# A change to a kernel

A Trainium2 kernel in raw Bass. Each change is traced through the code before it is run; then its result is given, and at the end why.

## The inputs

The reference program's inputs, by name, type and shape:

~~~text
x: float32 [16, 64, 256]
ctx_1024: float32 [16, 1601, 256]
mask_BxS2_bk0: bool [16, 1601]
L0_xattn_g1: float32 [256]
L0_xattn_b1: float32 [256]
L0_xattn_g2: float32 [256]
L0_xattn_b2: float32 [256]
L0_xattn_Wq: float32 [256, 1024]
L0_xattn_Wkv: float32 [256, 2048]
L0_xattn_Wout: float32 [1024, 256]
L0_attn_W_q: float32 [256, 256]
L0_attn_b_q: float32 [256]
L0_attn_W_k: float32 [256, 256]
L0_attn_b_k: float32 [256]
L0_attn_W_v: float32 [256, 256]
L0_attn_b_v: float32 [256]
L0_attn_W_o: float32 [256, 256]
L0_attn_b_o: float32 [256]
L0_ffn_w1: float32 [4, 256, 1024]
L0_ffn_b1: float32 [4, 1024]
L0_ffn_w2: float32 [4, 1024, 256]
L0_ffn_b2: float32 [4, 256]
L0_ffn_wr: float32 [256, 4]
L0_ffn_br: float32 [4]
~~~

## The kernel

This version passes the check below. Parts that the changes do not touch are left out, as marked.

~~~python
from contextlib import ExitStack
import numpy as np
import concourse.bass as bass
from concourse import mybir
ALU = mybir.AluOpType
ACT = mybir.ActivationFunctionType
AX = mybir.AxisListType
F32 = mybir.dt.float32
F32R = mybir.dt.float32r
BF16 = mybir.dt.bfloat16
U8 = mybir.dt.uint8
P = 128
B, L, D = 16, 64, 256
N = 1601
KD = D // P
# ... lines 16 to 18 left out
E4, HID = 4, 1024
HT = HID // P
ROWS = B * L
RT = ROWS // P
CH = 13
# ... lines 24 to 118 left out
class Batch:
    def __init__(self, off, turn=None):
        self.off, self.turn = off, turn
    def lin(self, k, c):
        n = self.off * k + c
        return n if self.turn is None else self.turn * k + n
    def use(self, e):
        if self.turn is None and self.off == 0:
            return USE0[e]
        return self.lin(NUSE, NUSE0 - NUSE + (USE_END if self.off == B else USE)[e])
    def bank(self, e):
        if self.turn is None and self.off == 0:
            return USE0[e] % 2
        return (NUSE0 + (USE_END if self.off == B else USE)[e]) % 2
    def least(self, k, c):
        return self.off * k + c
def wait(eng, sem, batch, k, c):
    assert batch.turn is None or batch.least(k, c) > 0
    if batch.least(k, c) > 0:
        eng.wait_ge(sem, batch.lin(k, c))
# ... lines 139 to 154 left out
def split_pair(pe, out, weights, moving, first, last):
    for n, (a, b) in enumerate(HL3):
        mm = pe.matmul(out, weights(a), moving(b), start=first and n == 0, stop=last and n == 2)
    return mm
class Link:
    def __init__(self, eng, sem, n, each, before):
        self.eng, self.sem, self.n, self.each, self.k = eng, sem, n, each, before
    def __call__(self, ins):
        self.k += 1
        ins.then_inc(self.sem, 1)
        self.eng.wait_ge(self.sem, self.n.lin(self.each, self.k))
class Context:
    def __init__(self, nc, ins, lat_scratch, q_scratch, W, ctx):
        def sb(name, shape, dt):
            return ctx.enter_context(nc.sbuf_tensor(name, shape, dt))
        def sem(name):
            return ctx.enter_context(nc.semaphore(name))
        self.W, self.rows, self.mask = W, ins["ctx"], ins["mask"]
        self.lat_scratch, self.q_scratch = lat_scratch, q_scratch
# ... lines 174 to 196 left out
    def load_rows(self, sp, n, index, g):
# ... lines 198 to 203 left out
        else:
            sp.dma_start(self.raw[L:P, 12, :], self.rows[index, TAIL:LAST, :]).then_inc(self.rows_in[3], 16)
            sp.dma_start(self.raw[0:L, 12, :], self.lat_scratch[index]).then_inc(self.rows_in[3], 16)
    def load_centre(self, sp, n, index):
        wait(sp, self.keys_done, n, 4, 0)
        wait(sp, self.k_full, n, 8, 0)
        sp.dma_start(self.raw[:, 13, :], self.rows[index, LAST, :].partition_broadcast(P)).then_inc(self.rows_in[4], 16)
# ... lines 211 to 214 left out
    def q_block_low(self, dve, n, queries):
        W = self.W
# ... lines 217 to 228 left out
    def q_block_high(self, act, n, queries):
        for h in range(2):
            s = slice(h * L, h * L + L)
            act.activation(self.W["qblk"][s, :, 0, s], queries[s, :, :], ACT.Copy).then_inc(self.qblk_high, 1)
    def mask_bias(self, pool, n):
        bias, mask8 = self.W["bias"], self.mask8
# ... lines 235 to 240 left out
    def deviations(self, pool, n, part):
# ... lines 242 to 244 left out
        link = Link(pool, self.pool_step, n, 18, 9 * part)
# ... lines 246 to 256 left out
        pool.tensor_tensor(self.shift[:, cols], self.rstd[:, cols], negmean, ALU.mult).then_inc(self.rstd_done, 1)
    def centre_key(self, eng, n):
        link = Link(eng, self.centre_step, n, 7, 0)
        wait(eng, self.norm_done, n, 14, 1)
        wait(eng, self.k_full, n, 8, 0)
        link(eng.tensor_tensor(self.xn0[:, :], self.raw[:, 13, :], self.W["g1"][:, :], ALU.mult))
        link(eng.tensor_tensor(self.xn0[:, :], self.xn0[:, :], self.W["b1"][:, :], ALU.add))
    def centre(self, eng, n, g):
        raw, g1 = self.raw, self.W["g1"]
        link = Link(eng, self.centre_step, n, 7, 2 + g)
        if g < 3:
            wait(eng, self.norm_done, n, 14, 4 * g + 5)
            rows = raw[:, 4 * g:4 * g + 4, :]
            link(eng.tensor_tensor(rows, rows, raw[:, 13:14, :].to_broadcast([P, 4, D]), ALU.subtract))
            eng.tensor_tensor(rows, rows, g1[:, :].unsqueeze(1).to_broadcast([P, 4, D]), ALU.mult
                              ).then_inc(self.keys_done, 1)
            return
        wait(eng, self.norm_done, n, 14, 14)
        wait(eng, self.keys_done, n, 4, 3)
        link(eng.tensor_tensor(raw[L:P, 12, :], raw[L:P, 12, :], raw[L:P, 13, :], ALU.subtract))
        link(eng.tensor_tensor(raw[L:P, 12, :], raw[L:P, 12, :], g1[L:P, :], ALU.mult))
        eng.tensor_tensor(raw[0:L, 12, :], raw[0:L, 12, :], self.xn0[0:L, :], ALU.subtract).then_inc(self.keys_done, 1)
        wait(eng, self.keys_done, n, 4, 4)
    def prepare(self, pool, n):
        self.deviations(pool, n, 0)
        self.centre_key(pool, n)
        self.centre(pool, n, 0)
# ... lines 284 to 294 stand in the diff
    wraw = sb("wraw", [P, 3, 2 * INNER], F32)
    wq = sb("wq", [P, KD, 2, INNER], F32R)
    qstage = sb("qstage", [P, B, PAIRS, L], F32)
    g2 = sb("g2", [P, D], F32)
    b2 = sb("b2", [P, D], F32)
    stats = sb("stats0", [P, RT, 6], F32)
    mv = sb("mv", [P, RT, 2], F32)
# ... lines 302 to 306 left out
    bank = [ctx.enter_context(nc.psum_tensor(f"bank0_{n}", [P, 512], F32)) for n in range(4)]
# ... lines 308 to 333 left out
    def _(sp):
        sp.dma_start(x[:, :, :], ins["x"].rearrange("(t p) d -> p t d", p=P)).then_inc(x_in, 16)
        sp.dma_start(g2[:, :], ins["g2"].partition_broadcast(P)).then_inc(g2_in, 16)
        sp.dma_start(b2[:, :], ins["b2x"].partition_broadcast(P)).then_inc(g2_in, 16)
# ... lines 338 to 342 left out
        sp.dma_start(W["g1"][:, :], ins["g1"].partition_broadcast(P)).then_inc(g1_in, 16)
        sp.dma_start(W["b1"][:, :], ins["b1x"].partition_broadcast(P)).then_inc(g1_in, 16)
        sp.dma_start(F.mask8[:, :], F.mask[0, :].partition_broadcast(P)).then_inc(F.mask_in, 16)
# ... lines 346 to 348 left out
        sp.dma_start(F.lat_scratch.rearrange("(t b) l d -> (b l) t d", b=2), lat[:, :, :]).then_inc(lat_out, 16)
# ... lines 350 to 359 left out
    def _(pool):
        chain = [0]
        def link(ins):
            chain[0] += 1
            ins.then_inc(pool0, 1)
            pool.wait_ge(pool0, chain[0])
# ... lines 366 to 377 left out
        pool.tensor_tensor(rboth[:, :], rstd1[:, :], rstd2[:, :], ALU.mult).then_inc(rboth_done, 1)
# ... lines 379 to 387 left out
    def _(dve):
# ... lines 389 to 395 left out
        for t in range(RT):
            dve.wait_ge(mv_done, t + 1)
            dve.scalar_tensor_tensor(out=lat[:, t, :], in0=x[:, t, :], scalar=mv[:, t, 0:1], in1=g2[:, :],
                                     op0=ALU.subtract, op1=ALU.mult).then_inc(scaled, 1)
        dve.wait_ge(rboth_done, 1)
        for t in range(RT):
            dve.wait_ge(scaled, t + 1)
            dve.scalar_tensor_tensor(out=lat[:, t, :], in0=lat[:, t, :], scalar=rboth[:, t:t + 1], in1=b2[:, :],
                                     op0=ALU.mult, op1=ALU.add).then_inc(lat_done, 1)
        for n in range(4):
            dve.wait_ge(high_done, n + 1)
            k, half = n % 2, n // 2
# ... lines 408 to 415 left out
        for g in range(4):
            F.centre(dve, first, g)
            if g in (0, 3):
# ... lines 419 to 421 left out
                dve.tensor_tensor(to[:, :, 1, :], src, to[:, :, 0, :].bitcast(F32), ALU.subtract).then_inc(wl_done, 1)
    @block.scalar
    def _(act):
        act.wait_ge(w_in[0], 16)
        act.activation(splits[0][1][:, :, 0, :], splits[0][0], ACT.Copy).then_inc(wh_done, 1)
        for n in range(4):
            act.wait_ge(bank_full, n + 1)
            k, half = n % 2, n // 2
            act.activation(latT[:, k, 0, half * 512:half * 512 + 512], bank[n][:, :], ACT.Copy).then_inc(high_done, 1)
        between = {5: (13, 0, 1), 6: (2, 3), 7: (4, 5), 8: (6, 7), 9: (8, 9), 10: (10, 11), 11: (12,)}
        for n in range(16):
            t, a = n // 4, 2 * (n % 4)
            act.wait_ge(bank_full, 5 + n)
            act.activation(qstage[:, 4 * t:4 * t + 4, a:a + 2, :].rearrange("p b a l -> p a b l"),
                           bank[n % 4][:, :].rearrange("p (a b l) -> p a b l", a=2, l=L),
                           ACT.Copy, scale=DX ** -0.5).then_inc(q_done, 1)
# ... lines 438 to 443 left out
            if n in (4, 15):
                m = 1 if n == 4 else 2
                act.wait_ge(w_in[m], 16)
                act.activation(splits[m][1][:, :, 0, :], splits[m][0], ACT.Copy).then_inc(wh_done, 1)
    @block.tensor
    def _(pe):
        pe.wait_ge(ident_done, 1)
        for n in range(4):
            k, half = n % 2, n // 2
            pe.wait_ge(lat_done, 4 * half + 4)
            for t in range(4):
                mm = pe.transpose(bank[n][:, t * P:(t + 1) * P], lat[:, 4 * half + t, k * P:(k + 1) * P], W["ident"][:, :])
            mm.then_inc(bank_full, 1)
        pe.wait_ge(wql_done, KD)
        for n in range(16):
# ... lines 459 to 464 left out
            for half in range(2):
                pair = 2 * (n % 4) + half
                for k in range(KD):
                    mm = split_pair(pe, bank[n % 4][:, half * 256:(half + 1) * 256],
                                    lambda q: wq[:, k, q, pair * P:(pair + 1) * P],
                                    lambda q: latT[:, k, q, t * 256:(t + 1) * 256], k == 0, k == KD - 1)
            mm.then_inc(bank_full, 1)
# ... lines 472 to 478 stand in the diff
    def ps(name):
        return ctx.enter_context(nc.psum_tensor(name, [P, 512], F32))
    def sem(name):
        return ctx.enter_context(nc.semaphore(name))
    raw, xn0, q_in, mask_in, val_done, score_out = F.raw, F.xn0, F.q_in, F.mask_in, F.val_done, F.score_out
    keys_done, mask_done, qblk_done, t_full, k_full = F.keys_done, F.mask_done, F.qblk_done, F.t_full, F.k_full
# ... lines 485 to 490 left out
    ystage, y_out = W["ystage"], W["y_out"]
# ... lines 492 to 503 left out
    k_high, k_done = sem("k_high"), sem("k_done1")
    x0_next = sem("x0_next")
    x0_done = sem("x0_done")
    val_high = sem("val_high")
    score_full = sem("score_full")
    max_done = sem("max_done")
    exp_done = sem("exp_done")
    rsum_done = sem("rsum_done")
    prob_done = sem("prob_done")
# ... lines 513 to 518 stand in the diff
        def load_q_mask(n, index):
            wait(sp, mask_done, n, 2, 0)
            wait(sp, qblk_done, n, 2, 0)
            sp.dma_start(q32[:, :, :], F.q_scratch[index]).then_inc(q_in, 16)
            sp.dma_start(F.mask8[:, :], F.mask[index, :].partition_broadcast(P)).then_inc(mask_in, 16)
        def store_y(b, h, e, index):
            sp.wait_ge(t_done, b.use(e) + 1)
            sp.dma_start(y_scratch[index, :, 4 * h:4 * h + 4, :], ystage[:, h, :, :]).then_inc(y_out[h], 16)
        def step(b, x, y):
            nxt = Batch(b.off + 1, b.turn)
            if b.off == B:
# ... lines 530 to 533 left out
            if ("B",) in y:
                F.load_centre(sp, nxt, nxt.lin(1, 0))
                wait(sp, val_done, nxt, 4, -3)
            if ("Y", 0) in x:
                store_y(b, 0, ("Y", 0), b.lin(1, -1))
# ... lines 539 to 555 left out
    def _(act):
        def half(b, events):
            for e in events:
                kind = e[0]
# ... lines 560 to 562 left out
                if kind == "Y":
                    wait(act, y_out[e[1]], b, 16, -16)
                    act.activation(ystage[0:L, e[1], :, :],
                                   bank[0:L, :].rearrange("p (a x) -> p a x", a=4)[:, :, 0:L], ACT.Copy).then_inc(t_high, 1)
                if kind == "T":
# ... lines 568 to 570 left out
                    act.activation(probT[:, slot, 0, :], bank[:, :], ACT.Copy).then_inc(t_high, 1)
                if kind == "Q":
                    wait(act, score_out, b, 32, 4 * e[1] - 4)
                    act.activation(qkT[:, e[1] % 2, :, 0, :], bank[:, 0:KD * P].rearrange("p (k x) -> p k x", k=KD),
                                   ACT.Copy).then_inc(t_high, 1)
                if kind == "K":
# ... lines 577 to 581 left out
                    if g == 3:
                        wait(act, x0_done, b, 1, 0)
                        act.activation(x0next[:, k:k + 1], bank[:, at + P:at + P + 1], ACT.Copy).then_inc(x0_next, 1)
                    act.activation(keyT[:, k, 0, a * P:z * P], bank[:, at:at + (z - a) * P], ACT.Copy).then_inc(k_high, 1)
# ... lines 586 to 590 left out
                if kind == "O":
# ... lines 592 to 594 left out
                    for k in range(KD):
                        act.activation(outT[:, k, 0, :], o_bank[k][:, :], ACT.Identity, bias=x0T[:, k:k + 1]).then_inc(out_high, 1)
                if kind == "N":
# ... lines 598 to 601 left out
                    act.activation(val[:, a:z, 0, :], raw[:, a:z, :], ACT.Copy).then_inc(val_high, 1)
# ... lines 603 to 610 left out
    def _(dve):
        def half(b, events):
            for e in events:
                kind = e[0]
# ... lines 615 to 617 left out
                if kind == "Y":
                    wait(dve, y_out[e[1]], b, 16, -16)
                    dve.tensor_copy(ystage[L:P, e[1], :, :],
                                    bank[L:P, :].rearrange("p (a x) -> p a x", a=4)[:, :, L:P]).then_inc(t_done, 1)
                if kind == "T":
                    slot, _ = value_bank(min(e[1], 1), e[2])
                    dve.tensor_tensor(probT[:, slot, 1, :], bank[:, :], probT[:, slot, 0, :].bitcast(F32),
                                      ALU.subtract).then_inc(t_done, 1)
                if kind == "Q":
                    dve.tensor_tensor(qkT[:, e[1] % 2, :, 1, :], bank[:, 0:KD * P].rearrange("p (k x) -> p k x", k=KD),
                                      qkT[:, e[1] % 2, :, 0, :].bitcast(F32), ALU.subtract).then_inc(t_done, 1)
                if kind == "K":
# ... lines 630 to 633 left out
                    dve.tensor_tensor(keyT[:, k, 1, a * P:z * P], bank[:, at:at + (z - a) * P],
                                      keyT[:, k, 0, a * P:z * P].bitcast(F32), ALU.subtract).then_inc(k_done, 1)
# ... lines 636 to 639 left out
                        dve.tensor_copy(maxes[:, :, 4:5], W["bias"][:, KEYS:KEYS + 1].unsqueeze(1).to_broadcast([P, PAIRS, 1]))
                    if j == 0:
                        dve.tensor_copy(prob[:, i, KEYS:KEYS + 1], W["bias"][:, KEYS:KEYS + 1])
                    wait(dve, score_full, b, 32, 4 * i + j + 1)
                    s = slice(j * QTR, (j + 1) * QTR)
                    apart(dve.tensor_tensor_reduce(out=prob[:, i, s], in0=s_bank[j][:, 0:QTR], in1=W["bias"][:, s],
                                                   scale=1.0, scalar=NEG, op0=ALU.add, op1=ALU.max,
                                                   accum_out=maxes[:, i, j:j + 1]), mask_done).then_inc(score_out, 1)
# ... lines 648 to 681 left out
    def _(pe):
        ident = W["ident"]
        def half(b, events):
            for e in events:
                kind = e[0]
# ... lines 687 to 762 left out
def constants(nc, ctx):
    return {"stage": ctx.enter_context(nc.sbuf_tensor("stage", [P, CH + 1, D], F32)),
            "ystage": ctx.enter_context(nc.sbuf_tensor("ystage", [P, 2, 4, L], F32)),
            "y_out": [ctx.enter_context(nc.semaphore(f"y_out{h}")) for h in range(2)],
            "self_in": [ctx.enter_context(nc.semaphore(f"self_in{n}")) for n in range(4)],
            "w1_in": ctx.enter_context(nc.semaphore("w1_in")),
            "ident": ctx.enter_context(nc.sbuf_tensor("ident", [P, P], F32)),
            "neghalf": ctx.enter_context(nc.sbuf_tensor("neghalf", [P, 16], F32))}
def shared(nc, ctx):
    def sb(name, shape, dt):
        return ctx.enter_context(nc.sbuf_tensor(name, shape, dt))
    return {
        "g1": sb("g1", [P, D], F32),
        "b1": sb("b1", [P, D], F32),
        "bias": sb("bias", [P, KEYS + 1], BF16),
# ... lines 778 to 781 left out
def block_2(nc, ins, y_scratch, x2, xn2T, W, ctx):
    def sb(name, shape, dt):
        return ctx.enter_context(nc.sbuf_tensor(name, shape, dt))
    def sem(name):
        return ctx.enter_context(nc.semaphore(name))
# ... lines 787 to 889 left out
        for to, name in ((bqk, "bqk"), (bv, "bv"), (bo, "bo")):
            sp.dma_start(to[:, :], ins[name].partition_broadcast(P)).then_inc(c_in, 16)
        sp.dma_start(rot[:, :, :], ins["rot"]).then_inc(c_in, 16)
        for to, name in ((causal, "causal"), (headmask, "headmask"), (vmask, "vmask")):
# ... lines 894 to 956 left out
        link = Chain(pool, own["pool"])
# ... lines 958 to 1002 left out
    def _(dve):
        link = Chain(dve, own["dve"])
        tmp, to = weights[0]
# ... lines 1006 to 1011 left out
        def low(to, src, high, done):
            dve.tensor_tensor(to, src, high.bitcast(F32), ALU.subtract).then_inc(S[done], 1)
        def run(name, t):
# ... lines 1015 to 1052 left out
            if name == "c2":
                dve.wait_ge(S["s_exp"], t + 1)
                link(dve.tensor_reduce(sm[:, z, :], sc[:, z, :, :], AX.X, ALU.add))
                dve.reciprocal(rsm[:, z, :], sm[:, z, :]).then_inc(S["sum_done"], 1)
            if name == "c3":
# ... lines 1058 to 1061 left out
                dve.tensor_tensor(att[:, z, :].rearrange("p (h i) -> p h i", h=H), bank[5][:, 0:D].rearrange("p (h i) -> p h i", h=H),
                                  rsm[:, z, :].unsqueeze(2).to_broadcast([P, H, DH]), ALU.mult).then_inc(S["att_done"], 1)
# ... lines 1064 to 1066 left out
            if name == "d2":
                dve.wait_ge(S["o_full"], t + 1)
                dve.wait_ge(S["x1b_done"], t + 1)
                dve.tensor_tensor(x2[:, t, :], bank[7][:, 0:D], x1[:, t, :], ALU.add).then_inc(S["x2_done"], 1)
# ... lines 1071 to 1085 left out
    def _(pe):
        ident = W["ident"]
        def run(name, t):
# ... lines 1089 to 1157 left out
            if name == "d1":
# ... lines 1159 to 1161 left out
                for k in range(KD):
                    mm = pe.transpose(bank[7][:, k * P:(k + 1) * P], att[:, z, k * P:(k + 1) * P], ident[:, :])
                mm.then_inc(S["attT_full"], 1)
            if name == "d2":
                pe.wait_ge(S["attT_low"], t + 1)
                pe.wait_ge(wl_done, 3)
                for k in range(KD):
                    mm = split_pair(pe, bank[7][:, 0:D], lambda q: attT[:, z, k, q, :], lambda q: wo[:, k, q, :],
                                    k == 0, k == KD - 1)
                mm.then_inc(S["o_full"], 1)
            if name == "d3":
                pe.wait_ge(S["xn2_done"], t + 1)
                for k in range(KD):
# ... lines 1175 to 1181 stand in the diff
        return ctx.enter_context(nc.semaphore(name))
    w1raw = staged(W["stage"], 0, KD, HID)
# ... lines 1184 to 1198 stand in the diff
    br = sb("br", [P, E4], F32)
    logit = sb("logit", [P, RT, E4], F32)
    rank = sb("rank", [P, RT, E4], F32)
# ... lines 1202 to 1263 stand in the diff
        sp.wait_ge(out_done3, 16 * RT)
    @block.scalar
    def _(act):
        def split_w1(e):
            wait(act, w1_in, e, 16, 16)
            wait(act, h_full, e, 16, 0)
# ... lines 1270 to 1300 stand in the diff
            wait(dve, w1_high, e, 1, 1)
# ... lines 1302 to 1378 stand in the diff
        def link(ins):
# ... lines 1380 to 1450 stand in the diff
    def flat(name):
        return np.ascontiguousarray(inputs[name])
    def lay(a):
        return np.ascontiguousarray(a)
    order = np.array([h * 16 + i for h in range(16) for i in (*range(0, 16, 2), *range(1, 16, 2))])
    wkv = flat("L0_xattn_Wkv")
    mask = flat("mask_BxS2_bk0")
    mask = np.concatenate([mask[:, :TAIL].reshape(B, P, CPP).transpose(0, 2, 1).reshape(B, TAIL), mask[:, TAIL:]], 1)
    half = np.arange(8, dtype=np.float32)
    theta = np.float32(1.0) / np.float32(10000.0) ** (half / np.float32(8))
    angle = (np.arange(P) % L).astype(np.float32)[:, None] * theta[None, :]
    parts = np.arange(P)
    arrays = {
        "x": lay(flat("x").reshape(ROWS, D)), "ctx": flat("ctx_1024"), "mask": lay(mask),
# ... lines 1465 to 1470 left out
        "w1": flat("L0_ffn_w1"), "w2": flat("L0_ffn_w2"), "b1": lay(flat("L0_ffn_b1").reshape(E4, HT, P).transpose(0, 2, 1)),
        "b2e": lay(flat("L0_ffn_b2").reshape(-1)), "wr": flat("L0_ffn_wr"), "br": flat("L0_ffn_br"),
# ... lines 1473 to 1476 left out
    }
    nc = bacc.Bacc("TRN2", target_bir_lowering=False, num_devices=1)
    in_map, ins = {}, {}
    for name, a in arrays.items():
        in_map[f"in_{name}"] = a
        ins[name] = nc.dram_tensor(f"in_{name}", a.shape, mybir.dt.from_np(a.dtype), kind="ExternalInput").ap()
    out = nc.dram_tensor("out", (ROWS, D), F32, kind="ExternalOutput").ap()
# ... lines 1484 to 1489 stand in the diff
~~~

## The check

Each version is built for the chip and then run in the instruction-level simulator with its race detector on. The run must end, and the outputs must be finite and agree with the reference within bounds. A version can fail by a data race, a semaphore race, a deadlock, NaN or inf, wrong values, a read of memory that it has not written, or a refusal by the build. The simulator fills memory that was never written with NaN and refuses most reads of bytes that still belong to an earlier tile.

## Change 1, to the kernel above

~~~diff
--- before.py
+++ after.py
@@ -284,11 +284,12 @@
         self.deviations(pool, n, 1)
         for g in range(1, 4):
             self.centre(pool, n, g)
-def block_0(nc, ins, F, W, ctx):
+def block_0(nc, ins, F, W, used, ctx):
     def sb(name, shape, dt):
         return ctx.enter_context(nc.sbuf_tensor(name, shape, dt))
     def sem(name):
-        return ctx.enter_context(nc.semaphore(name))
+        used.append(nc.alloc_semaphore(name))
+        return used[-1]
     x = sb("x0_rows", [P, RT, D], F32)
     lat = sb("lat", [P, RT, D], F32)
     latT = sb("latT", [P, KD, 2, ROWS], F32R)
@@ -472,7 +473,7 @@
 STAGED = (("wout", 0, PAIRS, D), ("wqk", PAIRS * D, KD, 2 * D), ("wvs", (PAIRS + 2 * KD) * D, KD, D))
 def staged(stage, at, k, width):
     return stage[:, :, :].rearrange("p c d -> p (c d)")[:, at:at + k * width].rearrange("p (k n) -> p k n", k=k)
-def block_1(nc, ins, F, y_scratch, shared, ctx):
+def block_1(nc, ins, F, y_scratch, shared, used, ctx):
     W = shared
     def sb(name, shape, dt):
         return ctx.enter_context(nc.sbuf_tensor(name, shape, dt))
@@ -513,6 +514,7 @@
     pv_done = sem("pv_done")
     out_high = sem("out_high")
     out_done = sem("out_done")
+    nc.clear_and_free_semaphores(used)
     block = ctx.enter_context(nc.Block())
     @block.sync
     def _(sp):
@@ -1175,7 +1177,9 @@
                     mm = pe.transpose(bank[7][:, k * P:(k + 1) * P], xn2[:, z, k * P:(k + 1) * P], ident[:, :])
                 mm.then_inc(S["xn2T_full"], 1)
         stages(run)
-def block_3(nc, ins, out, x2, xn2T, W, ctx):
+HRING = 8
+GATE_AT = (6, 7)
+def block_3(nc, ins, out, gate_scratch, x2, xn2T, W, ctx):
     def sb(name, shape, dt):
         return ctx.enter_context(nc.sbuf_tensor(name, shape, dt))
     def sem(name):
@@ -1184,15 +1188,19 @@
     w2raw = sb("w2raw", [P, HT, D], F32)
     w1 = sb("w1", [P, KD, 2, HID], F32R)
     w2 = sb("w2", [P, HT, 2, D], F32R)
-    b1 = sb("b1e", [P, HT], F32)
+    b1 = sb("b1e", [P, E4, HT], F32)
     b2 = sb("b2e", [P, E4, D], F32)
-    gb = sb("gb", [P, HT], F32)
-    gbs = sb("gbs", [P, 2, HT, P], F32R)
-    hid = sb("hid", [P, 2, 512], F32)
+    gb = sb("gb", [P, E4, HT], F32)
+    hid = sb("hid", [P, HRING, 512], F32)
     hT = sb("hT", [P, HT, 2, ROWS], F32R)
-    cexp = sb("cexp", [P, D], F32)
+    prod = sb("prod", [P, HT, D], F32)
+    cacc = sb("cacc", [P, D], F32)
     csum = sb("csum", [P, D], F32)
-    ydiff = sb("ydiff", [P, 2, D], F32)
+    ones = sb("ones", [P, P], F32)
+    diag = sb("diag", [P, RT, P], F32)
+    gate_all = sb("gate_all", [P, E4 - 1, ROWS], F32)
+    gate_rows = sb("gate_rows", [E4 * RT, P], F32)
+    ysum = sb("ysum", [P, 2, KD, 512], F32)
     wrraw = sb("wrraw", [P, KD, E4], F32)
     wr = sb("wr", [P, KD, 2, E4], F32R)
     rT = sb("rT", [E4, ROWS], F32)
@@ -1202,62 +1210,69 @@
     cmp = sb("cmp", [P, RT, E4], F32)
     top = sb("top", [P, RT, 1], F32)
     gate = sb("gate", [P, RT, E4], F32)
+    gate_e = sb("gate_e", [P, E4, RT], F32)
     gsum = sb("gsum", [P, RT, 1], F32)
-    gcur = sb("gcur", [P, RT], F32)
     hbank = [ctx.enter_context(nc.psum_tensor(f"hbank{n}", [P, 512], F32)) for n in range(2)]
-    ybank = [ctx.enter_context(nc.psum_tensor(f"ybank{n}", [P, 512], F32)) for n in range(3)]
-    rbank = [ctx.enter_context(nc.psum_tensor(f"rbank{n}", [P, 512], F32)) for n in range(3)]
+    ybank = [[ctx.enter_context(nc.psum_tensor(f"ybank{n}{k}", [P, 512], F32)) for k in range(KD)] for n in range(2)]
+    rbank = [ctx.enter_context(nc.psum_tensor(f"rbank{n}", [P, 512], F32)) for n in range(2)]
+    rT_bank, logit_bank, gate_bank = ybank[0], ybank[1][0], ybank[1][1]
     r_in = sem("r_in")
     b2_in = sem("b2_in")
     w1_in, w2_in, b1_in = W["w1_in"], sem("w2_in3"), sem("b1_in")
     wr_high, wr_done = sem("wr_high"), sem("wr_done")
     rT_full, rT_out = sem("rT_full"), sem("rT_out")
     r_full = sem("router_full")
+    logit_done = sem("logit_done")
     g_max, g_exp, g_done = sem("g_max"), sem("g_exp"), sem("g_done")
+    gateT_full, gateT_out = sem("gateT_full"), sem("gateT_out")
+    diag_done, gate0_full = sem("diag_done"), sem("gate0_full")
+    gate_in = [sem(f"gate_in{n}") for n in range(E4 - 1)]
     dve_step = sem("dve_step3")
-    b2_sum = sem("b2_sum")
     pool_step = sem("pool_step3")
+    sum_ready = sem("sum_ready")
     w1_high, w1_done = sem("w1_high"), sem("w1_done")
-    w2_high, w2_done = sem("w2_high3"), sem("w2_done3")
-    gb_done, gb_high, gb_low = sem("gb_done"), sem("gb_high"), sem("gb_low")
+    w2_high, w2_done, w2_used = sem("w2_high3"), sem("w2_done3"), sem("w2_used")
+    gb_done = sem("gb_done")
     h_full = sem("h_full")
     h_gelu = sem("h_gelu")
+    h_gated = sem("h_gated")
     h_high = sem("h_high")
     h_done = sem("h_done")
     y_full = sem("y_full")
-    y_got = sem("y_got")
-    y_add = sem("y_add")
-    c_add = sem("c_add")
-    g_cur = sem("g_cur")
+    y_out = sem("y_out3")
+    c_full, c_done, x2_plus = sem("c_full"), sem("c_done"), sem("x2_plus")
+    f_full = sem("f_full")
     fin_done = sem("fin_done")
     out_done3 = sem("out_done3")
-    def experts(eng, body):
-        body(Batch(0), True)
-        with eng.Fori(0, E4 - 2) as turn:
-            body(Batch(1, turn), True)
-        body(Batch(E4 - 1), False)
+    experts = [Batch(e) for e in range(E4)]
+    HALF = [slice(half * 512, half * 512 + 512) for half in range(2)]
     block = ctx.enter_context(nc.Block())
     @block.sync
     def _(sp):
         def load_w1(n):
             wait(sp, w1_done, n, 1, 0)
-            sp.dma_start(w1raw[:, :, :], ins["w1"][n.lin(1, 0)].rearrange("(k p) n -> p k n", p=P)).then_inc(w1_in, 16)
+            sp.dma_start(w1raw[:, :, :], ins["w1"][n.off].rearrange("(k p) n -> p k n", p=P)).then_inc(w1_in, 16)
         def load_w2(n):
             wait(sp, w2_done, n, 1, 0)
-            sp.dma_start(w2raw[:, :, :], ins["w2"][n.lin(1, 0)].rearrange("(k p) n -> p k n", p=P)).then_inc(w2_in, 16)
-            wait(sp, h_gelu, n, 16, 0)
-            wait(sp, gb_done, n, 1, 0)
-            sp.dma_start(b1[:, :], ins["b1"][n.lin(1, 0)]).then_inc(b1_in, 16)
+            wait(sp, w2_used, n, 1, 0)
+            sp.dma_start(w2raw[:, :, :], ins["w2"][n.off].rearrange("(k p) n -> p k n", p=P)).then_inc(w2_in, 16)
         sp.dma_start(wrraw[:, :, :], ins["wr"].rearrange("(k p) n -> p k n", p=P)).then_inc(r_in, 16)
         sp.dma_start(br[:, :], ins["br"].partition_broadcast(P)).then_inc(b2_in, 16)
-        load_w2(Batch(0))
+        sp.dma_start(b1[:, :, :], ins["b1"].rearrange("e p t -> p e t")).then_inc(b1_in, 16)
+        load_w2(experts[0])
         sp.dma_start(b2[:, :, :].rearrange("p e d -> p (e d)"), ins["b2e"].partition_broadcast(P)).then_inc(b2_in, 16)
-        def body(e, more):
-            if more:
-                n = Batch(e.off + 1, e.turn)
-                load_w1(n)
-                load_w2(n)
-        experts(sp, body)
+        load_w1(experts[1])
+        sp.wait_ge(gateT_out, 1)
+        sp.dma_start(gate_scratch, gate_rows[:, :]).then_inc(gate_in[0], 16)
+        sp.wait_ge(gate_in[0], 16)
+        for e in range(1, E4):
+            sp.dma_start(gate_all[:, e - 1, :],
+                         gate_scratch[RT * e:RT * e + RT, :].rearrange("t p -> (t p)").partition_broadcast(P)
+                         ).then_inc(gate_in[e - 1], 16)
+        load_w2(experts[1])
+        for e in range(2, E4):
+            load_w1(experts[e])
+            load_w2(experts[e])
         for t in range(RT):
             sp.wait_ge(fin_done, t + 1)
             sp.dma_start(out[t * P:(t + 1) * P, :], x2[:, t, :]).then_inc(out_done3, 16)
@@ -1270,31 +1285,40 @@
             act.activation(w1[:, :, 0, :], w1raw[:, :, :], ACT.Copy).then_inc(w1_high, 1)
         act.wait_ge(r_in, 16)
         act.activation(wr[:, :, 0, :], wrraw[:, :, :], ACT.Copy).then_inc(wr_high, 1)
-        split_w1(Batch(0))
+        split_w1(experts[0])
         for half in range(2):
             act.wait_ge(rT_full, half + 1)
-            act.activation(rT[:, half * 512:(half + 1) * 512], rbank[half][0:E4, :], ACT.Copy).then_inc(rT_out, 1)
-        def body(e, more):
-            wait(act, b1_in, e, 16, 16)
-            act.activation(gb[:, :], b1[:, :], ACT.Gelu).then_inc(gb_done, 1)
-            wait(act, y_full, e, 9, 0)
-            wait(act, gb_done, e, 1, 1)
-            act.activation(gbs[:, 0, :, :], gb[:, :].unsqueeze(2).to_broadcast([P, HT, P]), ACT.Copy).then_inc(gb_high, 1)
-            for m in range(2 * HT):
+            act.activation(rT[:, HALF[half]], rT_bank[half][0:E4, :], ACT.Copy).then_inc(rT_out, 1)
+        act.wait_ge(b1_in, 16)
+        act.activation(gb[:, :, :], b1[:, :, :], ACT.Gelu).then_inc(gb_done, 1)
+        for e in experts:
+            lag = HRING - 1 if e.off == 0 else 2
+            def gelu(m):
+                z, t = m % HRING, m % HT
+                wait(act, h_full, e, 16, m + 1)
+                wait(act, h_done, e, 16, m + 1 - HRING)
+                act.activation(hid[:, z, :], hbank[m % 2][:, :], ACT.Gelu, bias=b1[:, e.off, t:t + 1]).then_inc(h_gelu, 1)
+            def high(m):
                 half, t = divmod(m, HT)
-                z = m % 2
-                s = slice(half * 512, half * 512 + 512)
-                wait(act, h_full, e, 16, m + 1)
-                wait(act, h_done, e, 16, m - 1)
-                act.activation(hid[:, z, :], hbank[z][:, :], ACT.Gelu, bias=b1[:, t:t + 1]).then_inc(h_gelu, 1)
-                wait(act, h_gelu, e, 16, m + 1)
-                act.activation(hT[:, t, 0, s], hid[:, z, :], ACT.Copy).then_inc(h_high, 1)
-            if e.turn is None and e.off == 0:
-                act.wait_ge(g_max, 1)
-                act.activation(gate[:, :, :], gate[:, :, :], ACT.Exp).then_inc(g_exp, 1)
-            if more:
-                split_w1(Batch(e.off + 1, e.turn))
-        experts(act, body)
+                wait(act, h_gated, e, 16, m + 1)
+                act.activation(hT[:, t, 0, HALF[half]], hid[:, m % HRING, :], ACT.Copy).then_inc(h_high, 1)
+            for m in range(2 * HT + lag):
+                if m < 2 * HT:
+                    gelu(m)
+                if e.off == 0 and m == 2:
+                    act.wait_ge(g_max, 1)
+                    act.activation(gate[:, :, :], gate[:, :, :], ACT.Exp).then_inc(g_exp, 1)
+                if e.off == 0 and m == 6:
+                    act.wait_ge(gateT_full, 1)
+                    act.activation(gate_rows[:, :], gate_bank[0:E4 * RT, 0:P], ACT.Copy).then_inc(gateT_out, 1)
+                if m >= lag:
+                    high(m - lag)
+            if e.off < E4 - 1:
+                split_w1(experts[e.off + 1])
+        for half in range(2):
+            for k in range(KD):
+                act.wait_ge(y_full, 4 * E4 - 4 + 2 * half + k + 1)
+                act.activation(ysum[:, half, k, :], ybank[half][k][:, :], ACT.Copy).then_inc(y_out, 1)
     @block.vector
     def _(dve):
         def split_w1(e):
@@ -1302,77 +1326,73 @@
             dve.tensor_tensor(w1[:, :, 1, :], w1raw[:, :, :], w1[:, :, 0, :].bitcast(F32), ALU.subtract).then_inc(w1_done, 1)
         dve.wait_ge(wr_high, 1)
         dve.tensor_tensor(wr[:, :, 1, :], wrraw[:, :, :], wr[:, :, 0, :].bitcast(F32), ALU.subtract).then_inc(wr_done, 1)
-        split_w1(Batch(0))
+        split_w1(experts[0])
         dve.wait_ge(r_full, 1)
         dve.wait_ge(b2_in, 32)
-        dve.tensor_tensor(logit[:, :, :], rbank[2][:, 0:RT * E4].rearrange("p (t e) -> p t e", e=E4),
-                          br[:, :].unsqueeze(1).to_broadcast([P, RT, E4]), ALU.add).then_inc(dve_step, 1)
-        dve.wait_ge(dve_step, 1)
-        chain = [1]
+        dve.tensor_tensor(logit[:, :, :], logit_bank[:, 0:RT * E4].rearrange("p (t e) -> p t e", e=E4),
+                          br[:, :].unsqueeze(1).to_broadcast([P, RT, E4]), ALU.add).then_inc(logit_done, 1)
+        dve.wait_ge(logit_done, 1)
+        chain = [0]
         def link(ins):
             chain[0] += 1
             ins.then_inc(dve_step, 1)
             dve.wait_ge(dve_step, chain[0])
-        def rank_of(e):
+        link(dve.tensor_reduce(top[:, :, :], logit[:, :, :], AX.X, ALU.max))
+        dve.tensor_tensor(gate[:, :, :], logit[:, :, :], top[:, :, :].to_broadcast([P, RT, E4]), ALU.subtract
+                          ).then_inc(g_max, 1)
+        for e in range(E4):
             mine = logit[:, :, e:e + 1]
             link(dve.tensor_tensor(cmp[:, :, :], logit[:, :, :], mine.to_broadcast([P, RT, E4]), ALU.is_gt))
             if e:
                 link(dve.tensor_tensor(cmp[:, :, 0:e], logit[:, :, 0:e], mine.to_broadcast([P, RT, e]), ALU.is_ge))
             link(dve.tensor_reduce(rank[:, :, e:e + 1], cmp[:, :, :], AX.X, ALU.add))
-        def chosen():
-            link(dve.tensor_scalar(rank[:, :, :], rank[:, :, :], 2.0, None, ALU.is_lt))
-            link(dve.tensor_reduce(top[:, :, :], logit[:, :, :], AX.X, ALU.max))
-            dve.tensor_tensor(gate[:, :, :], logit[:, :, :], top[:, :, :].to_broadcast([P, RT, E4]), ALU.subtract
-                              ).then_inc(g_max, 1)
-        def gates():
-            dve.wait_ge(g_exp, 1)
-            link(dve.tensor_tensor(gate[:, :, :], gate[:, :, :], rank[:, :, :], ALU.mult))
-            link(dve.tensor_reduce(gsum[:, :, :], gate[:, :, :], AX.X, ALU.add))
-            link(dve.reciprocal(gsum[:, :, :], gsum[:, :, :]))
-            dve.tensor_tensor(gate[:, :, :], gate[:, :, :], gsum[:, :, :].to_broadcast([P, RT, E4]), ALU.mult
-                              ).then_inc(g_done, 1)
-        def body(e, more):
-            for m in range(2 * HT):
+        link(dve.tensor_scalar(rank[:, :, :], rank[:, :, :], 2.0, None, ALU.is_lt))
+        dve.wait_ge(g_exp, 1)
+        link(dve.tensor_tensor(gate[:, :, :], gate[:, :, :], rank[:, :, :], ALU.mult))
+        link(dve.tensor_reduce(gsum[:, :, :], gate[:, :, :], AX.X, ALU.add))
+        link(dve.reciprocal(gsum[:, :, :], gsum[:, :, :]))
+        dve.tensor_tensor(gate_e[:, :, :].rearrange("p e t -> p t e"), gate[:, :, :], gsum[:, :, :].to_broadcast([P, RT, E4]),
+                          ALU.mult).then_inc(g_done, 1)
+        dve.wait_ge(g_done, 1)
+        for t in range(RT):
+            dve.tensor_scalar(diag[:, t, :], W["ident"][:, :], gate_e[:, 0, t:t + 1], None, ALU.mult).then_inc(diag_done, 1)
+        dve.wait_ge(gb_done, 1)
+        for e in experts:
+            def gated(m):
                 half, t = divmod(m, HT)
-                s = slice(half * 512, half * 512 + 512)
+                if e.off == 0:
+                    dve.wait_ge(gate0_full, half + 1)
+                    g = rbank[half][:, :]
+                else:
+                    dve.wait_ge(gate_in[e.off - 1], 32 if e.off == 1 else 16)
+                    g = gate_all[:, e.off - 1, HALF[half]]
+                wait(dve, h_gelu, e, 16, m + 1)
+                dve.scalar_tensor_tensor(out=hid[:, m % HRING, :], in0=hid[:, m % HRING, :], scalar=gb[:, e.off, t:t + 1], in1=g,
+                                         op0=ALU.subtract, op1=ALU.mult).then_inc(h_gated, 1)
+            def low(m):
+                half, t = divmod(m, HT)
                 wait(dve, h_high, e, 16, m + 1)
-                dve.tensor_tensor(hT[:, t, 1, s], hid[:, m % 2, :], hT[:, t, 0, s].bitcast(F32), ALU.subtract).then_inc(h_done, 1)
+                dve.tensor_tensor(hT[:, t, 1, HALF[half]], hid[:, m % HRING, :], hT[:, t, 0, HALF[half]].bitcast(F32),
+                                  ALU.subtract).then_inc(h_done, 1)
+            for m in range(2 * HT + 2):
+                if m < 2 * HT:
+                    gated(m)
+                if m >= 2:
+                    low(m - 2)
                 if 4 <= m < 8:
                     if m == 4:
                         wait(dve, w2_in, e, 16, 16)
                     q = slice(2 * m - 8, 2 * m - 6)
                     dve.tensor_copy(w2[:, q, 0, :], w2raw[:, q, :]).then_inc(w2_high, 1)
-                if e.turn is None and e.off == 0:
-                    if m in (1, 3, 5, 7):
-                        rank_of(m // 2)
-                    if m == 12:
-                        chosen()
-            if more:
-                split_w1(Batch(e.off + 1, e.turn))
-            if e.turn is None and e.off == 0:
-                gates()
-            wait(dve, y_full, e, 9, 1)
-            dve.tensor_copy(cexp[:, :], ybank[0][:, 0:D]).then_inc(y_got, 1)
-            wait(dve, y_got, e, 9, 1)
-            dve.wait_ge(b2_sum, 1)
-            wait(dve, c_add, e, 1, 0)
-            dve.tensor_tensor(csum[:, :], csum[:, :], cexp[:, :], ALU.add).then_inc(c_add, 1)
-            dve.wait_ge(g_done, 1)
-            wait(dve, y_add, e, 8, 0)
-            dve.tensor_copy(gcur[:, :], gate[:, :, e.lin(1, 0)]).then_inc(g_cur, 1)
-            wait(dve, g_cur, e, 1, 1)
-            for t in range(RT):
-                wait(dve, y_full, e, 9, t + 2)
-                wait(dve, y_add, e, 8, t - 1)
-                dve.tensor_tensor(ydiff[:, t % 2, :], ybank[(t + 1) % 3][:, 0:D], cexp[:, :], ALU.subtract).then_inc(y_got, 1)
-                wait(dve, y_got, e, 9, t + 2)
-                dve.scalar_tensor_tensor(out=x2[:, t, :], in0=ydiff[:, t % 2, :], scalar=gcur[:, t:t + 1], in1=x2[:, t, :],
-                                         op0=ALU.mult, op1=ALU.add).then_inc(y_add, 1)
-                if not more:
-                    dve.wait_ge(c_add, E4)
-                    wait(dve, y_add, e, 8, t + 1)
-                    dve.tensor_tensor(x2[:, t, :], x2[:, t, :], csum[:, :], ALU.add).then_inc(fin_done, 1)
-        experts(dve, body)
+            if e.off < E4 - 1:
+                split_w1(experts[e.off + 1])
+        dve.wait_ge(sum_ready, 2)
+        dve.wait_ge(c_full, 1)
+        dve.tensor_tensor(csum[:, :], csum[:, :], rbank[0][:, 0:D], ALU.add).then_inc(c_done, 1)
+        dve.wait_ge(x2_plus, 1)
+        for t in range(RT):
+            dve.wait_ge(f_full, t + 1)
+            dve.tensor_tensor(x2[:, t, :], x2[:, t, :], rbank[(t + 1) % 2][:, 0:D], ALU.add).then_inc(fin_done, 1)
     @block.gpsimd
     def _(pool):
         chain = [0]
@@ -1380,71 +1400,116 @@
             chain[0] += 1
             ins.then_inc(pool_step, 1)
             pool.wait_ge(pool_step, chain[0])
+        pool.memset(ones[:, :], 1.0).then_inc(sum_ready, 1)
+        link(pool.memset(cacc[:, :], 0.0))
         pool.wait_ge(b2_in, 32)
         link(pool.tensor_tensor(b2[:, 0, :], b2[:, 0, :], b2[:, 1, :], ALU.add))
         link(pool.tensor_tensor(b2[:, 2, :], b2[:, 2, :], b2[:, 3, :], ALU.add))
-        pool.tensor_tensor(csum[:, :], b2[:, 0, :], b2[:, 2, :], ALU.add).then_inc(b2_sum, 1)
-        def body(e, more):
-            wait(pool, gb_high, e, 1, 1)
-            pool.tensor_tensor(gbs[:, 1, :, :], gb[:, :].unsqueeze(2).to_broadcast([P, HT, P]), gbs[:, 0, :, :].bitcast(F32),
-                               ALU.subtract).then_inc(gb_low, 1)
+        pool.tensor_tensor(csum[:, :], b2[:, 0, :], b2[:, 2, :], ALU.add).then_inc(sum_ready, 1)
+        pool.wait_ge(gb_done, 1)
+        for e in experts:
             wait(pool, w2_high, e, 4, 4)
             pool.tensor_tensor(w2[:, :, 1, :], w2raw[:, :, :], w2[:, :, 0, :].bitcast(F32), ALU.subtract
                                ).then_inc(w2_done, 1)
-        experts(pool, body)
+            pool.tensor_tensor(prod[:, :, :], w2raw[:, :, :], gb[:, e.off, :].unsqueeze(2).to_broadcast([P, HT, D]), ALU.mult
+                               ).then_inc(w2_used, 1)
+            pool.wait_ge(w2_used, e.off + 1)
+            link(pool.tensor_tensor(prod[:, 0:4, :], prod[:, 0:4, :], prod[:, 4:8, :], ALU.add))
+            link(pool.tensor_tensor(prod[:, 0:2, :], prod[:, 0:2, :], prod[:, 2:4, :], ALU.add))
+            link(pool.tensor_tensor(prod[:, 0, :], prod[:, 0, :], prod[:, 1, :], ALU.add))
+            link(pool.tensor_tensor(cacc[:, :], cacc[:, :], prod[:, 0, :], ALU.add))
+        pool.memset(prod[:, 0, :], 0.0).then_inc(sum_ready, 1)
+        pool.wait_ge(c_done, 1)
+        pool.tensor_tensor(x2[:, :, :], x2[:, :, :], csum[:, :].unsqueeze(1).to_broadcast([P, RT, D]), ALU.add
+                           ).then_inc(x2_plus, 1)
     @block.tensor
     def _(pe):
+        ident = W["ident"]
         pe.wait_ge(wr_done, 1)
         for side in range(2):
             for k in range(KD):
-                mm = split_pair(pe, rbank[side][0:E4, :], lambda q: wr[:, k, q, :],
-                                lambda q: xn2T[:, k, q, side * 512:(side + 1) * 512], k == 0, k == KD - 1)
+                mm = split_pair(pe, rT_bank[side][0:E4, :], lambda q: wr[:, k, q, :],
+                                lambda q: xn2T[:, k, q, HALF[side]], k == 0, k == KD - 1)
             mm.then_inc(rT_full, 1)
         for t in range(RT):
             pe.wait_ge(rT_out, 1 + t // 4)
-            mm = pe.transpose(rbank[2][:, t * E4:(t + 1) * E4], rT[:, t * P:(t + 1) * P], W["ident"][0:E4, 0:E4])
+            mm = pe.transpose(logit_bank[:, t * E4:(t + 1) * E4], rT[:, t * P:(t + 1) * P], ident[0:E4, 0:E4])
         mm.then_inc(r_full, 1)
-        def body(e, more):
+        def hidden(e, m):
+            half, t = divmod(m, HT)
+            wait(pe, h_gelu, e, 16, m - 1)
+            for k in range(KD):
+                mm = split_pair(pe, hbank[m % 2][:, :], lambda q: w1[:, k, q, t * P:(t + 1) * P],
+                                lambda q: xn2T[:, k, q, HALF[half]], k == 0, k == KD - 1)
+            mm.then_inc(h_full, 1)
+        def project(e, half, k):
+            for t in range(HT):
+                if k == 0:
+                    wait(pe, h_done, e, 16, 8 * half + t + 1)
+                mm = split_pair(pe, ybank[half][k][:, :], lambda q: w2[:, t, q, k * P:(k + 1) * P],
+                                lambda q: hT[:, t, q, HALF[half]], e.off == 0 and t == 0, e.off == E4 - 1 and t == HT - 1)
+            mm.then_inc(y_full, 1)
+        def give_back(t):
+            half = t // 4
+            pe.wait_ge(y_out, 2 * half + 2)
+            if t == 0:
+                pe.wait_ge(c_done, 1)
+            else:
+                pe.wait_ge(fin_done, t - 1)
+            for k in range(KD):
+                mm = pe.transpose(rbank[(t + 1) % 2][:, k * P:(k + 1) * P], ysum[:, half, k, (t % 4) * P:(t % 4 + 1) * P],
+                                  ident[:, :])
+            mm.then_inc(f_full, 1)
+        for e in experts:
             wait(pe, w1_done, e, 1, 1)
             for m in range(2 * HT):
-                half, t = divmod(m, HT)
-                s = slice(half * 512, half * 512 + 512)
-                wait(pe, h_gelu, e, 16, m - 1)
+                hidden(e, m)
+                if e.off == 0 and m == GATE_AT[0]:
+                    pe.wait_ge(g_done, 1)
+                    mm = pe.transpose(gate_bank[0:E4 * RT, 0:P], gate_e[:, :, :].rearrange("p e t -> p (e t)"), ident[:, :])
+                    mm.then_inc(gateT_full, 1)
+                if e.off == 0 and m == GATE_AT[1]:
+                    pe.wait_ge(sum_ready, 1)
+                    for half in range(2):
+                        pe.wait_ge(diag_done, 4 * half + 4)
+                        for t in range(4):
+                            mm = pe.matmul(rbank[half][:, t * P:(t + 1) * P], ones[:, :], diag[:, 4 * half + t, :],
+                                           start=True, stop=True)
+                        mm.then_inc(gate0_full, 1)
+            wait(pe, w2_done, e, 1, 1)
+            wait(pe, w2_high, e, 4, 4)
+            if e.off == 0:
+                pe.wait_ge(logit_done, 1)
+                pe.wait_ge(gateT_out, 1)
+            for half in range(2):
                 for k in range(KD):
-                    mm = split_pair(pe, hbank[m % 2][:, :], lambda q: w1[:, k, q, t * P:(t + 1) * P],
-                                    lambda q: xn2T[:, k, q, s], k == 0, k == KD - 1)
-                mm.then_inc(h_full, 1)
-            wait(pe, w2_done, e, 1, 1)
-            wait(pe, gb_low, e, 1, 1)
-            for r in range(RT + 1):
-                if r == 1:
-                    wait(pe, h_done, e, 16, 8)
-                if r == 5:
-                    wait(pe, h_done, e, 16, 16)
-                wait(pe, y_got, e, 9, r - 2)
-                for t in range(HT):
-                    mm = split_pair(pe, ybank[r % 3][:, 0:D],
-                                    (lambda q: gbs[:, q, t, :]) if r == 0 else (lambda q: hT[:, t, q, (r - 1) * P:r * P]),
-                                    lambda q: w2[:, t, q, :], t == 0, t == HT - 1)
-                mm.then_inc(y_full, 1)
-        experts(pe, body)
-def build(nc, ins, out, lat_scratch, q_scratch, y_scratch):
+                    project(e, half, k)
+                    if e.off == E4 - 1 and (half, k) == (0, 1):
+                        pe.wait_ge(sum_ready, 3)
+                        pe.matmul(rbank[0][:, 0:D], ones[:, :], cacc[:, :], start=True, stop=True).then_inc(c_full, 1)
+                    if e.off == E4 - 1 and (half, k) == (1, 0):
+                        for t in range(4):
+                            give_back(t)
+        for t in range(4, RT):
+            give_back(t)
+def build(nc, ins, out, lat_scratch, q_scratch, y_scratch, gate_scratch):
     with ExitStack() as ctx:
         W = constants(nc, ctx)
         with ExitStack() as cross:
             X = W | shared(nc, cross)
             F = Context(nc, ins, lat_scratch, q_scratch, X, cross)
+            used = []
             with ExitStack() as c:
-                block_0(nc, ins, F, X, c)
+                block_0(nc, ins, F, X, used, c)
             with ExitStack() as c:
-                block_1(nc, ins, F, y_scratch, X, c)
+                block_1(nc, ins, F, y_scratch, X, used, c)
         with ExitStack() as kept:
             x2 = kept.enter_context(nc.sbuf_tensor("x2", [P, RT, D], F32))
             xn2T = kept.enter_context(nc.sbuf_tensor("xn2T", [P, KD, 2, ROWS], F32R))
             with ExitStack() as c:
                 block_2(nc, ins, y_scratch, x2, xn2T, W, c)
             with ExitStack() as c:
-                block_3(nc, ins, out, x2, xn2T, W, c)
+                block_3(nc, ins, out, gate_scratch, x2, xn2T, W, c)
 def kernel(**inputs):
     import concourse.bacc as bacc
     from concourse.bass_utils import run_bass_kernel_spmd
@@ -1484,6 +1549,7 @@
     lat_scratch = nc.dram_tensor("lat_scratch", (B, L, D), F32, kind="Internal").ap()
     q_scratch = nc.dram_tensor("q_scratch", (B, P, PAIRS, L), F32, kind="Internal").ap()
     y_scratch = nc.dram_tensor("y_scratch", (B, P, PAIRS, L), F32, kind="Internal").ap()
-    build(nc, ins, out, lat_scratch, q_scratch, y_scratch)
+    gate_scratch = nc.dram_tensor("gate_scratch", (E4 * RT, P), F32, kind="Internal").ap()
+    build(nc, ins, out, lat_scratch, q_scratch, y_scratch, gate_scratch)
     r = run_bass_kernel_spmd(nc, [in_map], core_ids=[0])
     return r.results[0]["out"].reshape(B, L, D)
~~~

### Trace

1. Hunks in order.
- `block_0` takes its semaphores from `nc.alloc_semaphore` into `used`. `block_1` calls `nc.clear_and_free_semaphores(used)` after its own are made, before its Block.
- `block_3` tensors: new `hid` ring of 8, `prod`, `cacc`, `ones`, `diag`, `gate_all`, `gate_rows`, `ysum`, `gate_e`; `b1`/`gb` hold all experts.
- PSUM: `hbank` 2, `ybank` 2x2, `rbank` 2, with `rT_bank`, `logit_bank`, `gate_bank` aliasing `ybank`.
- SP: expert loads unrolled, gate round trip through `gate_scratch`.
- ACT, DVE, Pool, PE: the gate moves onto the hidden layer, y accumulates transposed over four experts, and `give_back` transposes it.
- `build`/`kernel`: the `gate_scratch` argument and DRAM tensor.

2. Semaphores of `block_0`. Could a clear meet a live wait? The names in `used` are local to `block_0`; the printed part of `block_1` reaches earlier semaphores only through `F` and `W`, and its own are allocated before the free, so none shares a number. The clear stands between the two Blocks. Lines of `block_0` that wait for its last DMAs are left out; the old context exit also ended these semaphores there. Nothing printed puts an increment beside the clear.

3. SBUF in bytes per partition. Kept: stage 14336, ystage 2048, ident 512, neghalf 64, x2 8192, xn2T 16384: 41536. `block_3`: w2raw 8192, w1 16384, w2 16384, b1 128, b2 4096, gb 128, hid 16384, hT 65536, prod 8192, cacc 1024, csum 1024, ones 512, diag 4096, gate_all 12288, gate_rows 512, ysum 8192, wrraw 32, wr 64, rT 4096, br 16, and the small router tensors 704: 167984. The total is 209520. The Trainium skill's SBUF page gives about 208 KiB, so about 3,300 remain. PSUM is 2+4+2 = 8 banks, exactly full; it fits.

4. Router banks. PE writes `ybank[0][side]`, ACT copies and raises `rT_out`; transposes go to `ybank[1][0]`, DVE reads and raises `logit_done`; gates go to `ybank[1][1]`, ACT reads and raises `gateT_out`. Does the first `project` overwrite an unread bank? PE has already passed `rT_out` 2 and, at `e.off == 0`, waits for `logit_done` and `gateT_out`. All four banks are free by then.

5. Gate chain, cycle check. DVE: `top`, then `gate = logit - top` with `g_max`. ACT takes `Exp` at m=2; meanwhile DVE's ranks touch only `logit`, `cmp`, `rank`. DVE then waits `g_exp`, normalises into `gate_e`, raises `g_done`, and writes eight `diag` tiles. PE after hidden(6) waits `g_done`; hidden(6) needed `h_gelu` 5, and gelu(4) lies after Exp, whose `g_max` needs only `r_full`. ACT at m=6 waits `gateT_full`, which PE issues right after. PE after hidden(7), needing gelu(5), waits `sum_ready` 1 and `diag_done` 4, 8; nothing of these needs ACT again. No cycle.

6. Ring with e=0, lag 7. ACT m=7: gelu(7), high(0), which needs `h_gated` 1; DVE gated(0) needs `gate0_full` 1 from PE after hidden(7), available. gelu(8) waits `h_done` 1: low(0) comes on DVE after gated(2), which needs `h_gelu` 3, and needs high(0). gelu(9) waits `h_done` 2: high(1) ran at m=8. In general high(j) at trip j+7 follows gelu(j+7), which waits `h_done` j, that is low(j-1): DVE reaches it after gated(j+1), whose gelu is long done. The last seven trips have no gelu. With lag 2, e=1: gelu(0) waits `h_done` 16-7 = 9, met; high(0) waits `h_gated` 17; DVE needs `h_gelu` 17. The ring closes without waiting on itself.

7. Are slots reused safely? gelu(m) overwrites `hid[m%8]` after `h_done` of m-8; that low followed high, so both readers are done. `hbank[m%2]`: hidden(m) waits `h_gelu` 16e+m-1, the gelu two back.

8. `hT` has lost its wait on `y_full`. Could expert 1's high(0) overwrite `hT` while PE projects expert 0? high(0) waits h_gated 17, which waits h_gelu 17, which waits `h_full` 17, raised by a hidden matmul issued after all of `project(0)`. The skill's TensorE page says matmuls start and complete in program order, so the older reads are done. The same chain guards `w2` high (copied after gated(4)) and Pool's low half (after `w2_high`). `w1` is guarded by `wait(act, h_full, e, 16, 0)`.

9. Loads. `load_w1(experts[1])` waits `w1_done` 1, raised early. `load_w2(experts[1])` waits `w2_done` 1 and `w2_used` 1, so both Pool readers are finished, and DVE's copy preceded them. SP's `gateT_out` stall needs only expert 0. ACT's split for expert 1 needs `w1_in` 32, whose load precedes that stall. `gate_in[0]`: the store brings 16, SP waits 16, the e=1 load brings 32, and DVE waits 32; the others wait 16. DRAM read follows write by `sp.wait_ge(gate_in[0], 16)`.

10. Layout. `gate_e` [128,4,8] becomes 32 rows of 128, row 8e+t; `gate_scratch[8e:8e+8]` flattened is token t*128+p, as in `xn2T`. `ones.T @ diag` gives gate[j] on every partition, four disjoint 128-column starts in each bank; start clears bits, not data, and nothing accumulates. `b1` is (4,128,8) in DRAM, so `e p t -> p e t` is right.

11. Arithmetic. Old: gate*(y - c) + sum(b2 + c). New: sum of ((h - gb)*g)@w2, plus csum, where `cacc` sums `w2raw*gb` over t and e, and `ones` sums over partitions. These agree. DVE's `scalar_tensor_tensor` has one PSUM tensor input, `g` at e=0; GpSimd touches SBUF only.

12. Accumulation. Each `ybank[half][k]` starts only at e=0, t=0, n=0 and fills its own 512-column bank; later matmuls there lack start until the end. Intervening transposes and matmuls use `hbank` and `rbank`. `y_full` rises 4 per expert; ACT waits 13..16.

13. Tail. The `cacc` matmul into `rbank[0]` waits `sum_ready` 3, raised after the final linked addition to `cacc`; expert 0's reads of `rbank` ended long before. DVE adds and raises `c_done`; Pool adds csum to `x2`, `x2_plus`; DVE waits for it. give_back(0) writes `rbank[1]`; give_back(1) writes `rbank[0]`, with `fin_done` 0 trivial. Is that bank still being read? `c_done` was awaited at t=0. give_back(2) waits `fin_done` 1, reader of `rbank[1]`. At (1,0) all `h_done` are met, so ACT reaches the `ysum` copies and supplies `y_out` 2; later ones need 4 after project(1,1). No stall.

14. Forecast: no printed line leads to a fault. The riskiest access is expert 1's write of `hT` without the old `y_full` wait, closed by `wait(act, h_full, e, 16, m + 1)` behind PE's program order. Remaining doubt lies in the unseen end of `block_0` with the new clear, and the space margin of about 3,300 bytes. A pass is expected.

Verdict before the run: it passes the check (chance of passing: 83 in 100).

### Result

The version passed the check. It also gave the right result on a Trainium2 chip.

## Why change 1 passed

A near version failed with a semaphore race:

~~~text
SemaphoreRace: Activation (I-1070) increments semaphore 129:k_high from 0 to 1 but is not ordered after Pool (I-611), which cleared it: on hardware the increment may land before that and be discarded.
~~~

From that version to this one:

~~~diff
--- before.py
+++ after.py
@@ -474,5 +474,5 @@
 def staged(stage, at, k, width):
     return stage[:, :, :].rearrange("p c d -> p (c d)")[:, at:at + k * width].rearrange("p (k n) -> p k n", k=k)
-def block_1(nc, ins, F, y_scratch, shared, ctx):
+def block_1(nc, ins, F, y_scratch, shared, used, ctx):
     W = shared
     def sb(name, shape, dt):
@@ -515,4 +515,5 @@
     out_high = sem("out_high")
     out_done = sem("out_done")
+    nc.clear_and_free_semaphores(used)
     block = ctx.enter_context(nc.Block())
     @block.sync
@@ -1501,7 +1502,6 @@
             with ExitStack() as c:
                 block_0(nc, ins, F, X, used, c)
-            nc.clear_and_free_semaphores(used)
             with ExitStack() as c:
-                block_1(nc, ins, F, y_scratch, X, c)
+                block_1(nc, ins, F, y_scratch, X, used, c)
         with ExitStack() as kept:
             x2 = kept.enter_context(nc.sbuf_tensor("x2", [P, RT, D], F32))
~~~

The place where the near version broke is the release of `block_0`'s semaphores.

`nc.clear_and_free_semaphores(used)` clears the numbers and returns them to the allocator. In this version it stands after the last printed `sem(...)` of `block_1`, just before `block = ctx.enter_context(nc.Block())`. Semaphores such as `k_high` were therefore allocated while `used` was still held. None of them can carry a number that the clear touches.

In the near version the call stood in `build`, before `block_1`. There `sem("k_high")` could receive a freed number, and the message shows the result. Activation (I-1070) raised `129:k_high` from 0 to 1 with no order after Pool (I-611), which had cleared it, so on hardware the increment may be discarded. The two versions differ only in where the call stands and in passing `used` along.

The rule comes from the message: a later increment must be ordered after the clear of its semaphore. The architecture page of the Trainium skill adds that engines run in parallel and synchronize only through semaphores. Program order between Pool's clear and Activation's increment therefore gives nothing.

Later blocks may reuse the freed numbers. Likely the work and block end in between order that.

The trace in hindsight. The forecast was right. Step 2 decided it: "its own are allocated before the free, so none shares a number" is exactly what the near version lacked.

Step 5 is too narrow where it says that `g_max` needs only `r_full`: DVE also passes `wait_ge(b2_in, 32)` before it writes `logit`, but those loads wait for nothing in the gate chain, so no cycle follows.

The recounts hold: 41536 + 167984 = 209520 bytes, leaving about 3,300 of about 212,800. `y_full` waits are 13 to 16, `h_done` is 9 for expert 1's first gelu, and `gate_in[0]` reaches 32 for expert 1.

Step 2 rested partly on the left-out end of `block_0`, and it did not follow the freed numbers into `block_2` and `block_3`. The pass settles that doubt for the simulator, and the space margin of step 3 as well. The chip run gave the right result but does not prove every schedule.

To carry over. When a change clears and frees semaphores between two blocks, check whether the next block's semaphores are allocated before or after the free: a freed number taken after it needs the clear ordered before every engine's first increment.
